# A change to a kernel

A Trainium2 kernel in raw Bass for eight cores. Each change is traced through the code before it is run; then its result is given, and at the end why.

## The inputs

From the reference program:

~~~python
kernel_name = 'mk_seq_postln_d1_jaxref_2048_ff2b0a'
def setup_inputs(seed: int = 0):
    np.random.seed(seed)
    _w = jnp.asarray
    def _L0_attn_setup():
        import jax, jax.numpy as jnp
        import numpy as np
        H = 16
        KVH = 4
        D = 128
        HID = 2048
        EPS = 1e-06
        GROUPS = H // KVH
        def elu_plus_one(x):
            return jax.nn.elu(x) + 1.0
        def _repeat_kv(x, b, s):
            x = x.reshape(b, s, KVH, 1, D)
            x = jnp.broadcast_to(x, (b, s, KVH, GROUPS, D))
            return x.reshape(b, s, H * D)
        def _split_heads(x, b, s, nh):
            return x.reshape(b, s, nh, D).transpose(0, 2, 1, 3)
        key = jax.random.key(seed)
        ks = jax.random.split(key, 8)
        s = 0.02
        return {'hidden_states': jax.random.normal(ks[0], (2, 4096, HID), jnp.float32), 'Wq': jax.random.normal(ks[1], (H * D, HID), jnp.float32) * s, 'bq': jnp.zeros((H * D,), jnp.float32), 'Wk': jax.random.normal(ks[2], (KVH * D, HID), jnp.float32) * s, 'bk': jnp.zeros((KVH * D,), jnp.float32), 'Wv': jax.random.normal(ks[3], (KVH * D, HID), jnp.float32) * s, 'bv': jnp.zeros((KVH * D,), jnp.float32), 'Wo': jax.random.normal(ks[4], (HID, H * D), jnp.float32) * s}
    _L0_attn_in = _L0_attn_setup()
    def _L0_ffn_setup():
        import jax, jax.numpy as jnp
        import numpy as np
        D_MODEL = 2048
        D_FF = 8192
        def absmean_quant(w):
            scale = jnp.mean(jnp.abs(w))
            mask = (jnp.abs(w) >= scale * 0.7).astype(w.dtype)
            return jnp.sign(w) * mask
        key = jax.random.key(seed)
        k_x, k_w1, k_w2 = jax.random.split(key, 3)
        x = jax.random.normal(k_x, (4, 4096, D_MODEL), dtype=jnp.float32)
        w1 = jax.random.normal(k_w1, (D_FF, D_MODEL), dtype=jnp.float32)
        b1 = jnp.zeros((D_FF,), dtype=jnp.float32)
        w2 = jax.random.normal(k_w2, (D_MODEL, D_FF), dtype=jnp.float32)
        b2 = jnp.zeros((D_MODEL,), dtype=jnp.float32)
        return {'x': x, 'w1': w1, 'b1': b1, 'w2': w2, 'b2': b2}
    _L0_ffn_in = _L0_ffn_setup()
    _d = {
        "L0_attn_hidden_states": _L0_attn_in["hidden_states"],
        "L0_attn_Wq": _L0_attn_in["Wq"],
        "L0_attn_bq": _L0_attn_in["bq"],
        "L0_attn_Wk": _L0_attn_in["Wk"],
        "L0_attn_bk": _L0_attn_in["bk"],
        "L0_attn_Wv": _L0_attn_in["Wv"],
        "L0_attn_bv": _L0_attn_in["bv"],
        "L0_attn_Wo": _L0_attn_in["Wo"],
        "L0_ffn_w1": _L0_ffn_in["w1"],
        "L0_ffn_b1": _L0_ffn_in["b1"],
        "L0_ffn_w2": _L0_ffn_in["w2"],
        "L0_ffn_b2": _L0_ffn_in["b2"],
    }
    _x0 = _d["L0_attn_hidden_states"]
    _d["L0_attn_hidden_states"] = jax.random.normal(jax.random.fold_in(jax.random.key(seed), 1), (4, 4096, 2048), dtype=_x0.dtype)
    del _x0
    return _d
~~~

## The kernel

This version passes the check below. Parts that the changes do not touch are left out, as marked.

~~~python
import contextlib
import numpy as np
import concourse.bass as bass
import concourse.mybir as mybir
from concourse.bass_utils import run_bass_kernel_spmd
F32 = mybir.dt.float32
BF16 = mybir.dt.bfloat16
FP8 = mybir.dt.float8e4
AF = mybir.ActivationFunctionType
ALU = mybir.AluOpType
EPS_ATTN = 1e-6
EPS_LN = 1e-5
# ... lines 13 to 16 left out
KB = 1024
# ... lines 18 to 29 left out
NU = 64
# ... lines 31 to 53 left out
WO_BANK = [7, 1, 2, 0]
CL_BANK = [[3, 1, 2, 0], [4, 7, 5, 6], [0, 1, 2, 3], [4, 5, 6, 7]]
F2_BANK = [[4, 5, 6, 7], [0, 1, 2, 3]]
THR1_ITEM = 30
# ... lines 58 to 64 stand in the diff
    es = contextlib.ExitStack()
    def din(name, shape):
        return nc.dram_tensor(name, shape, F32, kind="ExternalInput").ap()
    xb = din("xb", [8, 4, 128, 2048])
    xres = din("xres", [16, 128, 2048])
    wkh = din("wkh", [4, 128, 2048])
# ... lines 71 to 75 left out
    bq = din("bq", [128, 16])
    bk = din("bk", [128, 512])
    bv = din("bv", [128, 512])
    b1 = din("b1", [128, 64])
# ... lines 80 to 95 stand in the diff
    mbf, mbb, mb8 = MB.ap(), MB.bitcast(BF16).ap(), MB.bitcast(FP8).ap()
    mcf, mcb, mc8 = MC.ap(), MC.bitcast(BF16).ap(), MC.bitcast(FP8).ap()
    ident = nc.alloc_sbuf_tensor("ident", [128, 128], BF16).ap()
    kvsb = nc.alloc_sbuf_tensor("kvsb", [128, 512], BF16).ap()
    ksrep = nc.alloc_sbuf_tensor("ksrep", [128, 512], BF16).ap()
    bq_sb = nc.alloc_sbuf_tensor("bq_sb", [128, 16], F32).ap()
    bq1_sb = nc.alloc_sbuf_tensor("bq1_sb", [128, 16], F32).ap()
    b1_sb = nc.alloc_sbuf_tensor("b1_sb", [128, 64], F32).ap()
    stats = nc.alloc_sbuf_tensor("stats", [128, 8 * 24], F32).ap()
# ... lines 105 to 110 stand in the diff
    c_eps_ln = nc.alloc_sbuf_tensor("c_eps_ln", [128, 1], F32).ap()
    PBt = [nc.alloc_psum_tensor(f"PB{i}", [128, 512], F32) for i in range(8)]
    PB = [t.ap() for t in PBt]
# ... lines 114 to 118 left out
    def x_quarter(blk, q):
        base = r3 if blk < 4 else r1
        o = (blk % 4) * 8192 + q * 2048
        return base[:, o:o + 2048]
# ... lines 123 to 126 left out
    def stage(j):
        return maf[:, j * 2048:(j + 1) * 2048] if j < 2 else mbf[:, 0:2048]
# ... lines 129 to 131 left out
    bk1bc, bvbc = mbf[:, 2048:2560], mbf[:, 2560:3072]
# ... lines 133 to 171 left out
        base, o = (rw, 0) if g < 2 else (r1, 0)
        o += ic * 1024 + (g % 2) * 512
        return base[:, o:o + 512]
    def wo_pair(half, pr):
        base, o = (rw, 0) if half == 0 else (r1, 0)
# ... lines 177 to 184 left out
    def zt(i):
        return mcf[:, 2048 + (i % 2) * 512: 2048 + (i % 2 + 1) * 512]
    def w2q_sb(s, g, q):
        if s == 0 and g == 0 and q < W2_PRE:
# ... lines 189 to 194 stand in the diff
        o = (j % 2) * 5120 + i * 1024
        return rw8[:, o:o + 1024]
# ... lines 197 to 199 left out
    def xsum(P, i):
        o = (P * 3 + i) * 4096
        return r1[:, o:o + 4096]
    def tq(u, i):
# ... lines 204 to 212 stand in the diff
    def hid(fc, half):
        if half == 0:
            o = (24576 + fc * 512) if fc < 12 else (fc - 12) * 512 if fc < 60 else 30720 + (fc - 60) * 512
            return r1[:, o:o + 512]
        if fc < 32:
            return rw[:, fc * 512:(fc + 1) * 512]
        return r3[:, 16384 + (fc - 32) * 512: 16384 + (fc - 31) * 512]
    def hid_rows(a, b, half):
# ... lines 221 to 229 stand in the diff
        return stats[:, (c % 8) * 24:(c % 8 + 1) * 24]
    def sem(name):
# ... lines 232 to 240 stand in the diff
    d_wq = sems("d_wq", 3)
    d_wo = sems("d_wo", 2)
    d_yi, d_y, d_x1 = sems("d_yi", 3), sems("d_y", 3), sems("d_x1_", 3)
    d_w2s = sems("d_w2s", 2)
# ... lines 245 to 253 stand in the diff
    (v_init, v_kb, v_sk, v_sv, v_kvev, v_m, v_sq, v_at, v_y, v_bn, v_ag, v_x1, v_xb, v_thr,
     v_b, v_w1, v_w2, v_z, v_bz, v_ln, v_lt, v_bs, v_q, v_wk) = [
        sem(n) for n in ("v_init", "v_kb", "v_sk", "v_sv", "v_kvev", "v_m", "v_sq", "v_at", "v_y",
                         "v_bn", "v_ag", "v_x1", "v_xb", "v_thr", "v_b", "v_w1", "v_w2", "v_z",
                         "v_bz", "v_ln", "v_lt", "v_bs", "v_q", "v_wk")]
    a_e, a_abs, a_eq, a_l, a_r, a_x1T, a_ls, a_rs, a_h, a_c, a_ls2, a_rs2 = [
        sem(n) for n in ("a_e", "a_abs", "a_eq", "a_l", "a_r", "a_x1T", "a_ls", "a_rs", "a_h",
                         "a_c", "a_ls2", "a_rs2")]
    p_id, p_b2, p_bs, p_q = [sem(n) for n in ("p_id", "p_b2", "p_bs", "p_q")]
    M1, M4, M5, M6, M7, M2, M3 = range(1, 8)
    def n_m(u, i):
        return 7 * (u - NU_CL) + i
    C1, C4, C5 = 1, 2, 3
    def n_c(u, i):
        return 3 * (u - NU_CL) + i
    VF1, VF2, VH1, VF, VC21, VH2, VC12, VC22 = range(1, 9)
    def n_q(u, i):
        return 8 * (u - NU_CL) + i
# ... lines 272 to 274 left out
    def n_hs(j):
        return 16 * (j + 1)
    Q5, Q1, Q6, Q7, Q2 = range(1, 6)
    def n_qs(j, i):
        return 5 * (j - NU_CL // 2) + i
# ... lines 280 to 299 left out
    def w2_signal(r):
        return d_s7 if r < W2_PRE else (d_st[0], d_st[1], d_mc)[(r - W2_PRE) % 3]
    def w2_load_no(r):
        if r < W2_PRE:
# ... lines 304 to 323 stand in the diff
            e.dma_start(out=stage(w_slot(i)), in_=w_tile(i)).then_inc(d_st[w_slot(i)], 16)
        for i in range(NW_ATT):
            load_w(i)
# ... lines 327 to 365 left out
        for u in range(NU):
# ... lines 367 to 369 left out
            if u + 2 in PRE2_QUAD:
                load_w2(PRE2_QUAD.index(u + 2))
            if 5 + u < NFC and u >= 1:
                load_w1(4 + u)
        load_w1(NFC - 1)
# ... lines 375 to 431 stand in the diff
        e.memset(ident, 1.0).then_inc(p_id)
        e.wait_ge(p_id, 1)
        e.affine_select(ident, ident, pattern=[[-1, 128]], compare_op=ALU.is_equal, fill=0.0,
                        base=0, channel_multiplier=1).then_inc(p_id)
        for blk in range(1, 8):
            for q in range(4):
                e.dma_start(out=x_quarter(blk, q), in_=xb[blk, q]).then_inc(
# ... lines 439 to 470 left out
        def sum_block(j, i):
            a11, a12 = w_half_block(2 * j, 0), w_half_block(2 * j, 1)
            a21, a22 = w_half_block(2 * j + 1, 0), w_half_block(2 * j + 1, 1)
# ... lines 474 to 478 left out
            else:
# ... lines 480 to 483 left out
                e.tensor_tensor(w_sum(j, k), x, y, op, saturate=False).then_inc(p_q)
        for i in (Q5, Q1, Q6, Q7, Q2):
            sum_block(2, i)
        for u in range(NU_CL, NU):
            j, P = u // 2, u % 2
# ... lines 489 to 543 stand in the diff
            e.wait_ge(v_sv, sc + 1)
            for h in range(4):
                ins = e.matmul(PB[4 + h][:, 0:129], sk_sb(sc)[:, h * 128:(h + 1) * 128],
                               sv_sb(sc)[:, h * 129:(h + 1) * 129],
                               start=(sc == 0), stop=(sc == NSC - 1))
            ins.then_inc(t_kv)
        def quarter(blk, q, w, done):
            for c in range(4):
                if q == 0 and w is wv_sb:
                    e.wait_ge(v_kb, 4 * blk + c + 1)
                elif q == 0 and blk == 1:
                    e.wait_ge(v_sv, c + 1)
                for dc in range(4 * q, 4 * q + 4):
                    ins = e.matmul(PB[c], x_oth(blk, dc)[:, c * 128:(c + 1) * 128], w(dc),
# ... lines 558 to 571 stand in the diff
            quarter(0, q, wv_sb, t_v)
        for q in range(4):
            e.wait_ge(d_xq[q], 16)
# ... lines 575 to 578 left out
        for sc in range(8, NSC):
            blk, cc = sc // 4, sc % 4
# ... lines 581 to 689 left out
        for u in range(NU_CL, NU):
# ... lines 691 to 727 left out
            else:
                e.wait_ge(v_q, n_q(u - 1, VH1))
            product(u, M7, w_sum(j, 3), xsum(P, 2))
            if P == 0:
                e.wait_ge(p_q, n_qs(j, Q2))
            if not first:
                e.wait_ge(v_q, n_q(u - 1, VF))
            product(u, M2, w_sum(j, 4), xblk(P, 0, 0))
# ... lines 736 to 787 stand in the diff
        e.memset(c_eps_at, EPS_ATTN).then_inc(v_init)
        e.memset(c_eps_ln, EPS_LN).then_inc(v_init)
# ... lines 790 to 801 stand in the diff
            if 4 <= sc < 8:
                e.wait_ge(v_sk, sc - 3)
            elif sc >= 10:
                e.wait_ge(v_sk, sc - 1)
            e.tensor_tensor(kb1(sc), PB[bank], bk1bc, ALU.add).then_inc(v_kb)
# ... lines 807 to 966 left out
        for P in range(2):
# ... lines 968 to 1004 left out
        def evict_z(s, g, c):
            i = s * 32 + g * 8 + c
            e.wait_ge(t_z, i + 1)
            e.wait_ge(d_zt[i % 2], 16 * (i // 2 + 1))
            e.tensor_tensor(zt(i), PB[F2_BANK[c // 4][c % 4]], zt(i), ALU.add).then_inc(v_z)
            e.wait_ge(v_z, i + 1)
            e.bn_stats(st(c, g), zt(i)).then_inc(v_bz)
        def aggregate(s):
            e.wait_ge(v_bz, 32 * (s + 1))
            e.wait_ge(a_rs, NCH)
            for c in range(8):
                e.bn_aggr(mv[:, 2 * c:2 * c + 2], st_all(c)).then_inc(v_lt)
        for q in range(W2_PRE, 16):
# ... lines 1018 to 1027 stand in the diff
                for q in range(12, 16):
                    tern_w2(g + 1, q)
                for c in range(4):
# ... lines 1031 to 1065 stand in the diff
            e.wait_ge(d_st[j], N_W[i])
            e.activation(stage(j), stage(j), AF.Abs, accum_out=wsum[:, i:i + 1]).then_inc(a_abs)
# ... lines 1068 to 1072 left out
        for sc in range(NSC):
# ... lines 1074 to 1076 left out
            e.activation(ek(sc), kb1(sc), AF.Exp, bias=c_none).then_inc(a_e)
            for i in w_behind_kv(sc):
                abs_tile(i)
        def inverse(m):
# ... lines 1081 to 1083 left out
            else:
                e.wait_ge(v_sk, NSC)
# ... lines 1086 to 1092 stand in the diff
            if n >= 2:
                e.wait_ge(v_sq, n - 1)
            e.activation(eq(n), PB[n % 3], AF.Exp, bias=bq_sb[:, ic:ic + 1]).then_inc(a_eq)
# ... lines 1096 to 1127 left out
        def rstd_all():
            e.wait_ge(v_lt, 8)
            e.wait_ge(v_x1, NCH)
            e.activation(lnv, mv.rearrange("p (c two) -> p c two", two=2)[:, :, 1], AF.Ln,
                         bias=c_eps_ln).then_inc(a_ls2)
            e.wait_ge(a_ls2, 1)
            e.activation(rstd, lnv, AF.Exp, scale=-0.5).then_inc(a_rs2)
        def load_x1r(s, g, c):
            i = s * 32 + g * 8 + c
            if i == 0:
                for j in range(3):
                    e.wait_ge(d_x1[j], 16 * (6 if j == 0 else 5))
                e.wait_ge(v_thr, N_THR[2])
            if i >= 2:
                e.wait_ge(d_zs[i % 2], n_zst(i - 2))
                e.wait_ge(v_bz, i - 1)
            e.dma_start(out=zt(i), in_=x1s[s * 8 + c, :, g * 512:(g + 1) * 512]).then_inc(d_zt[i % 2], 16)
# ... lines 1145 to 1161 stand in the diff
                gelu(u, th, par, PB[CL_BANK[u][o]])
                if o % 2 == 1:
# ... lines 1164 to 1173 left out
        for u in range(NU_CL, NU):
# ... lines 1175 to 1192 left out
            e.wait_ge(v_q, n_q(u, VF))
            gelu(u, 0, 0, tq(u, 3))
            e.wait_ge(v_q, n_q(u, VC21))
            gelu(u, 0, 1, tq(u, 1))
        store_hid(NU - 1, 0)
        e.wait_ge(v_q, n_q(NU - 1, VC12))
        gelu(NU - 1, 1, 0, tq(NU - 1, 2))
# ... lines 1200 to 1236 stand in the diff
        block.vector(vector_program)
        block.scalar(scalar_program)
# ... lines 1239 to 1265 left out
        b, half = c // 2, c % 2
# ... lines 1267 to 1280 left out
        b, half = c // 2, c % 2
        outp[b, half * 2048:(half + 1) * 2048, :] = res.results[c]["out"]
    return outp
~~~

## The check

Each version is built for the chip and then run in the instruction-level simulator with its race detector on. The run must end, and the outputs must be finite and agree with the reference within bounds. A version can fail by a data race, a semaphore race, a deadlock, NaN or inf, wrong values, a read of memory that it has not written, or a refusal by the build. The simulator fills memory that was never written with NaN and refuses most reads of bytes that still belong to an earlier tile.

## Change 1, to the kernel above

~~~diff
--- before.py
+++ after.py
@@ -58,7 +58,9 @@
 W1_PRE = 4
 PRE_ITEM = [48, 52, 56, 60]
 PRE2_QUAD = [40, 43, 46, 49, 52, 55, 58]
-LN_FIRST = 4
+NV = 8
+NSUM = 16
+SUM_MC = 20
 W2_PRE = 7
 def build_nc():
     nc = bass.Bass("TRN2", target_bir_lowering=False)
@@ -80,16 +82,18 @@
     b2 = din("b2", [128, 2048])
     out = nc.dram_tensor("out", [2048, 2048], F32, kind="ExternalOutput").ap()
     x1s = nc.dram_tensor("x1s", [16, 128, 2048], F32, kind="Internal").ap()
-    hd = nc.dram_tensor("hd", [2, 2, 128, 64 * 512], BF16, kind="Internal").ap()
+    hd = nc.dram_tensor("hd", [2, 128, 64 * 512], BF16, kind="Internal").ap()
+    hdc = nc.dram_tensor("hdc", [2, 4, 128, 64 * 128], BF16, kind="Internal").ap()
+    w2s = nc.dram_tensor("w2s", [2, 5, 128, 32 * 512], FP8, kind="Internal").ap()
     zs = nc.dram_tensor("zs", [16, 128, 2048], F32, kind="Internal").ap()
-    w2qd = nc.dram_tensor("w2qd", [4, 128, 64 * 512], FP8, kind="Internal").ap()
+    w2qd = nc.dram_tensor("w2qd", [4, 128, 64 * 256], BF16, kind="Internal").ap()
     R1 = nc.alloc_sbuf_tensor("R1", [128, 32768], BF16)
     R3 = nc.alloc_sbuf_tensor("R3", [128, 32768], BF16)
     RW = nc.alloc_sbuf_tensor("RW", [128, 16384], BF16)
     MA = nc.alloc_sbuf_tensor("MA", [128, 4096], F32)
     MB = nc.alloc_sbuf_tensor("MB", [128, 4096], F32)
     MC = nc.alloc_sbuf_tensor("MC", [128, 3072], F32)
-    r1, r1f = R1.ap(), R1.bitcast(F32).ap()
+    r1, r1f, r18 = R1.ap(), R1.bitcast(F32).ap(), R1.bitcast(FP8).ap()
     r3, r3f, r38 = R3.ap(), R3.bitcast(F32).ap(), R3.bitcast(FP8).ap()
     rw, rwf, rw8 = RW.ap(), RW.bitcast(F32).ap(), RW.bitcast(FP8).ap()
     maf, mab = MA.ap(), MA.bitcast(BF16).ap()
@@ -105,6 +109,9 @@
     mv = nc.alloc_sbuf_tensor("mv", [128, 16], F32).ap()
     lnv = nc.alloc_sbuf_tensor("lnv", [128, 8], F32).ap()
     rstd = nc.alloc_sbuf_tensor("rstd", [128, 8], F32).ap()
+    mv2 = nc.alloc_sbuf_tensor("mv2", [128, 16], F32).ap()
+    lnv2 = nc.alloc_sbuf_tensor("lnv2", [128, 8], F32).ap()
+    rstd2 = nc.alloc_sbuf_tensor("rstd2", [128, 8], F32).ap()
     thr = nc.alloc_sbuf_tensor("thr", [128, 8], F32).ap()
     c_none = nc.alloc_sbuf_tensor("c_none", [128, 1], F32).ap()
     c_eps_at = nc.alloc_sbuf_tensor("c_eps_at", [128, 1], F32).ap()
@@ -189,6 +196,11 @@
             o = 2 * q * KB if q < 4 else (2 + 2 * q) * KB
             return mb8[:, o:o + 2 * KB]
         return r38[:, q * 2048:(q + 1) * 2048]
+    def w2q_pairs(g, q):
+        if g == 0 and q < W2_PRE:
+            o = q * KB if q < 4 else (1 + q) * KB
+            return mbb[:, o:o + KB]
+        return r3[:, q * 1024:(q + 1) * 1024]
     def w_half_block(fc, hf):
         return w1q_sb(fc)[:, hf * 1024:(hf + 1) * 1024]
     def w_sum(j, i):
@@ -204,9 +216,11 @@
         o = 2560 + ((u % 2) * 4 + i) * 512
         return rwf[:, o:o + 512]
     def hb(P, half, par):
-        base, o = (rw, 13312) if P == 0 else (r1, 30720)
-        o += half * 1024 + par * 512
-        return base[:, o:o + 512]
+        if P == 1:
+            v = hb_half(1, half).rearrange("p (c two s) -> p c two s", c=4, two=2)
+            return v[:, :, par, :]
+        o = 13312 + half * 1024 + par * 512
+        return rw[:, o:o + 512]
     def hb_half(P, half):
         base, o = (rw, 13312) if P == 0 else (r1, 30720)
         return base[:, o + half * 1024: o + (half + 1) * 1024]
@@ -221,9 +235,36 @@
         base, o = (r1, (24576 + a * 512) if a < 12 else (a - 12) * 512 if a < 60 else 30720) if half == 0 else (
             (rw, a * 512) if a < 32 else (r3, 16384 + (a - 32) * 512))
         return base[:, o:o + (b - a) * 512]
-    def zre(c):
-        return stage(c % 3)
-    zbuf = stage
+    zre = mbf[:, 0:2048]
+    def w_blk(i):
+        if i == 1:
+            return r18[:, 0:16 * KB]
+        base, o = {2: (rw8, 0), 3: (r38, 0), 4: (rw8, 16), 5: (r38, 32), 6: (r38, 16), 7: (r38, 48)}[i]
+        return base[:, o * KB:(o + 16) * KB]
+    def h_slot(k):
+        if k < 6:
+            return r1[:, 8192 + k * 4096: 8192 + (k + 1) * 4096]
+        return mbb[:, 4096:8192] if k == 6 else mcb[:, 0:4096]
+    H_SLOT = [(2, 5, 6, 3, 0, 1, 4, 7)]
+    for v in range(1, NV):
+        p = H_SLOT[-1]
+        H_SLOT.append((p[1], p[4], p[5], p[2], p[7], p[0], p[3], p[6]))
+    def h_op(v, i):
+        return h_slot(H_SLOT[v][i - 1])
+    def z_sum(v, half, j):
+        o = half * 2048 + (v % 2 if v < 4 else 1) * 1024 + j * 512
+        return maf[:, o:o + 512]
+    def z_pair(v, half):
+        o = half * 2048 + (v % 2 if v < 4 else 1) * 1024
+        return maf[:, o:o + 1024]
+    def z_row(half):
+        return maf[:, half * 2048:(half + 1) * 2048]
+    def sum_in(n, l, k):
+        o = (n % 2) * 4 * KB + (2 * l + k) * KB
+        return mb8[:, o:o + KB]
+    def sum_out(n, k):
+        o = ((5 * n + k) % 4) * KB
+        return mb8[:, 10 * KB + o: 11 * KB + o] if n < SUM_MC else mc8[:, 8 * KB + o: 9 * KB + o]
     def st(c, g):
         return stats[:, (c % 8) * 24 + g * 6:(c % 8) * 24 + (g + 1) * 6]
     def st_all(c):
@@ -232,9 +273,9 @@
         return es.enter_context(nc.semaphore(name))
     def sems(name, n):
         return [sem(f"{name}{i}") for i in range(n)]
-    d_bq, d_b1, d_bk, d_bv, d_b2 = [sem(n) for n in ("d_bq", "d_b1", "d_bk", "d_bv", "d_b2")]
-    d_wk, d_wv, d_x0, d_xq = sems("d_wk", 4), sems("d_wv", 4), sems("d_x0_", 4), sems("d_xq", 4)
-    d_x = sems("d_x", 8)
+    d_con, d_b2 = sem("d_con"), sem("d_b2")
+    d_wk0, d_kx, d_wv, d_xq = sem("d_wk0"), sems("d_kx", 4), sems("d_wv", 4), sems("d_xq", 4)
+    d_x = {blk: sem(f"d_x{blk}") for blk in range(2, 8)}
     d_st = sems("d_st", 3)
     d_h = sems("d_h", 3)
     d_s7, d_mc = sem("d_s7"), sem("d_mc")
@@ -245,9 +286,10 @@
     d_hs = sems("d_hs", 4)
     d_ha, d_hb = sems("d_ha", 4), sems("d_hb", 4)
     d_zt, d_zs = sems("d_zt", 2), sems("d_zs", 2)
-    d_zl, d_o1, d_zb, d_o2 = sems("d_zl", 3), sems("d_o1_", 3), sems("d_zb", 3), sems("d_o2_", 3)
-    d_w2l = sems("d_w2l", 4)
-    d_o3 = sem("d_o3")
+    d_zl, d_o1, d_o2 = sem("d_zl"), sem("d_o1"), sems("d_o2_", 2)
+    d_sr, d_sw = sems("d_sr", 2), sems("d_sw", 4)
+    d_wl, d_xr, d_zo = sems("d_wl", 7), sems("d_xr", 4), sems("d_zo", 2)
+    v_ln2 = sem("v_ln2")
     t_k, t_v, t_kv, t_q, t_n, t_qk, t_wo, t_tr, t_thr, t_cl, t_m, t_w2, t_z = [
         sem(n) for n in ("t_k", "t_v", "t_kv", "t_q", "t_n", "t_qk", "t_wo", "t_tr", "t_thr",
                          "t_cl", "t_m", "t_w2", "t_z")]
@@ -304,20 +346,34 @@
             return 16 * (r + 1)
         j = (r - W2_PRE) % 3
         return 16 * ((N_ST[j] + 32 if j < 2 else 0) + (r - W2_PRE) // 3 + 1)
+    G5, G2, G1, G4, G3, G7, G6 = range(1, 8)
+    A11, A12, A22, A21 = range(4)
+    F_LAST = {G5: 2, G2: 4, G1: 6, G4: 8, G3: 10, G7: 11, G6: 12}
+    def n_f(v, i):
+        return n_m(NU - 1, M3) + 7 * v + i
+    def n_v(v, k):
+        return n_q(NU - 1, VC22) + 12 * v + k
+    S5, D12, S2, S1, D21 = range(1, 6)
+    def n_s(v, k):
+        return 8 + 5 * v + k
+    def n_sw(n, r):
+        return 16 * len(range(r, 5 * n, 4))
+    def f_bank(v, i):
+        return (7 * v + i + 3) % 8
     def n_zst(i):
         return 16 * (i // 2 + 1)
     def sync_program(e):
-        e.dma_start(out=stage(0), in_=wkh[0]).then_inc(d_wk[0], 16)
-        e.dma_start(out=bk1bc, in_=bk).then_inc(d_bk, 16)
-        e.dma_start(out=bvbc, in_=bv).then_inc(d_bv, 16)
-        e.dma_start(out=bq_sb, in_=bq).then_inc(d_bq, 16)
-        e.dma_start(out=b1_sb, in_=b1).then_inc(d_b1, 16)
+        e.dma_start(out=stage(0), in_=wkh[0]).then_inc(d_wk0, 16)
+        e.dma_start(out=bk1bc, in_=bk).then_inc(d_con, 16)
+        e.dma_start(out=bvbc, in_=bv).then_inc(d_con, 16)
+        e.dma_start(out=bq_sb, in_=bq).then_inc(d_con, 16)
+        e.dma_start(out=b1_sb, in_=b1).then_inc(d_con, 16)
         e.wait_ge(v_sk, 8)
         e.wait_ge(t_kv, 8)
-        def load_hid(P, half, a, b, signal):
-            e.wait_ge(d_hs[2 * P + half], n_hs((b - 1) // 2))
+        def load_hid(half, a, b, signal):
+            e.wait_ge(d_hs[half], n_hs((b - 1) // 2))
             e.dma_start(out=hid_rows(a, b, half),
-                        in_=hd[P, half, :, a * 512:b * 512]).then_inc(signal, 16)
+                        in_=hd[half, :, a * 512:b * 512]).then_inc(signal, 16)
         def load_w(i):
             if W_PREV[i] >= 0:
                 e.wait_ge(a_abs, W_PREV[i] + 1)
@@ -375,57 +431,94 @@
         load_w2(W2_PRE)
         load_w2(W2_PRE + 1)
         e.wait_ge(v_w2, W2_PRE)
-        load_hid(0, 0, 0, 12, d_ha[0])
+        load_hid(0, 0, 12, d_ha[0])
         e.wait_ge(t_m, n_m(62, M3))
-        load_hid(0, 0, 12, 36, d_ha[1])
+        load_hid(0, 12, 36, d_ha[1])
         e.wait_ge(t_m, n_m(63, M3))
         for r in range(W2_PRE + 2, W2_PRE + 5):
             load_w2(r)
-        load_hid(0, 0, 36, 60, d_ha[2])
+        load_hid(0, 36, 60, d_ha[2])
         for r in range(W2_PRE + 5, 15):
             load_w2(r)
         e.wait_ge(d_hs[2], n_hs(31))
         e.wait_ge(d_hs[3], n_hs(31))
-        load_hid(0, 0, 60, 64, d_ha[3])
+        load_hid(0, 60, 64, d_ha[3])
         e.wait_ge(v_q, n_q(63, VC22))
         e.wait_ge(a_h, n_h(63, H22))
         e.wait_ge(d_hs[1], n_hs(31))
-        load_hid(0, 1, 0, 16, d_hb[0])
+        load_hid(1, 0, 16, d_hb[0])
         load_w2(15)
         for i in range(1, 4):
             load_w2(15 + i)
-            load_hid(0, 1, 16 * i, 16 * i + 16, d_hb[i])
+            load_hid(1, 16 * i, 16 * i + 16, d_hb[i])
         for r in range(19, 64):
             load_w2(r)
+        def load_h(v, k):
+            half, kk = (0, 0, 1, 1)[k], (0, 1, 1, 0)[k]
+            dst = h_op(v, {A11: G3, A12: G7, A22: G4, A21: G6}[k])
+            e.dma_start(out=dst, in_=hdc[half, v % 4, :, kk * 4096:(kk + 1) * 4096]).then_inc(d_ha[k], 16)
+        def load_w(gp, i):
+            if i == G5:
+                src = w2qd[2 * gp + 1, :, 8192:16384]
+            elif i == G2:
+                src = w2qd[2 * gp, :, 0:8192]
+            else:
+                src = w2s[gp, {G1: 0, G4: 1, G3: 2, G6: 3, G7: 4}[i]]
+            dst = {G5: r1, G2: rw}[i][:, 0:8192] if i in (G5, G2) else w_blk(i)
+            e.dma_start(out=dst, in_=src).then_inc(d_wl[i - 1], 16)
         e.wait_ge(t_z, 28)
-        load_hid(1, 0, 0, 12, d_ha[0])
-        load_hid(1, 0, 12, 36, d_ha[1])
-        load_hid(1, 0, 36, 60, d_ha[2])
-        load_hid(1, 0, 60, 64, d_ha[3])
-        def reload_w2(g, qt):
-            if qt < 3:
-                e.wait_ge(t_w2, 15 * (3 + g) + 4 * (qt + 1))
-            else:
-                e.wait_ge(t_z, 8 * (4 + g))
-            e.dma_start(out=r38[:, qt * 8192:(qt + 1) * 8192],
-                        in_=w2qd[g, :, qt * 8192:(qt + 1) * 8192]).then_inc(d_w2l[qt], 16)
+        for k in (A11, A12, A22, A21):
+            load_h(0, k)
         e.wait_ge(d_w2s[0], 16 * 32)
         e.wait_ge(d_w2s[1], 16 * 32)
-        for qt in range(4):
-            reload_w2(0, qt)
-        for i in range(4):
-            load_hid(1, 1, 16 * i, 16 * i + 16, d_hb[i])
-        for g in range(1, 4):
-            for qt in range(4):
-                reload_w2(g, qt)
-        for j in range(3):
-            e.wait_ge(d_o2[j], 16 * (3 if j < 2 else 2))
-        e.wait_ge(d_o3, 16)
+        load_w(0, G5)
+        e.wait_ge(t_w2, 45 + 4)
+        load_w(0, G2)
+        for r in range(4):
+            e.wait_ge(d_sw[r], n_sw(NSUM, r))
+        e.wait_ge(t_w2, 45 + 8)
+        load_w(0, G1)
+        load_w(0, G4)
+        e.wait_ge(t_w2, 45 + 12)
+        load_w(0, G3)
+        e.wait_ge(t_z, 32)
+        load_w(0, G7)
+        load_w(0, G6)
+        for v in range(1, NV):
+            if v == 1:
+                e.wait_ge(v_w2, 64)
+            else:
+                e.wait_ge(t_m, n_f(v - 2, G6))
+            load_h(v, A11)
+            e.wait_ge(t_m, n_f(v - 1, G5))
+            load_h(v, A12)
+            if v == 4:
+                load_w(1, G5)
+                e.wait_ge(t_m, n_f(3, G2))
+                load_w(1, G2)
+            e.wait_ge(t_m, n_f(v - 1, G1))
+            load_h(v, A22)
+            e.wait_ge(t_m, n_f(v - 1, G4))
+            e.wait_ge(v_bs, n_s(v - 1, D21))
+            load_h(v, A21)
+            if v == 4:
+                for r in range(4):
+                    e.wait_ge(d_sw[r], n_sw(2 * NSUM, r))
+                load_w(1, G1)
+                load_w(1, G4)
+                for i in (G3, G7, G6):
+                    e.wait_ge(t_m, n_f(3, i))
+                    load_w(1, i)
+        e.wait_ge(v_ln2, 9)
+        e.dma_start(out=out[1920:2048, 1024:2048], in_=z_row(1)[:, 1024:2048]).then_inc(d_o2[1], 16)
+        e.wait_ge(d_o2[0], 16 * 4)
+        e.wait_ge(d_o2[1], 16 * 5)
+        e.wait_ge(d_o1, 16 * 8)
     def gpsimd_program(e):
         for q in range(4):
             if q >= 1:
-                e.dma_start(out=rw[:, q * 2048:(q + 1) * 2048], in_=wkh[q]).then_inc(d_wk[q], 16)
-            e.dma_start(out=x_quarter(0, q), in_=xb[0, q]).then_inc(d_x0[q], 16)
+                e.dma_start(out=rw[:, q * 2048:(q + 1) * 2048], in_=wkh[q]).then_inc(d_kx[q], 16)
+            e.dma_start(out=x_quarter(0, q), in_=xb[0, q]).then_inc(d_kx[q], 16)
         for q in range(4):
             e.dma_start(out=rw[:, 8192 + q * 2048: 8192 + (q + 1) * 2048],
                         in_=wvh[q]).then_inc(d_wv[q], 16)
@@ -489,55 +582,47 @@
             if j + 1 < 32:
                 for i in (Q5,) if P == 0 else (Q1, Q6, Q7, Q2):
                     sum_block(j + 1, i)
-        def store_w2(g, q):
-            e.wait_ge(v_w2, g * 16 + q + 1)
-            e.dma_start(out=w2qd[g, :, q * 2048:(q + 1) * 2048],
-                        in_=w2q_sb(0, g, q)).then_inc(d_w2s[g % 2], 16)
-        def store_z(s, g, c):
-            i = s * 32 + g * 8 + c
-            e.wait_ge(v_z, i + 1)
-            e.dma_start(out=zs[s * 8 + c, :, g * 512:(g + 1) * 512], in_=zt(i)).then_inc(d_zs[i % 2], 16)
-        for q in range(16):
-            store_w2(0, q)
-        for c in range(4):
-            store_z(0, 0, c)
-        for g in range(4):
-            if g < 3:
-                for q in range(12):
-                    store_w2(g + 1, q)
-            for c in range(4, 8):
-                store_z(0, g, c)
-            if g < 3:
-                for q in range(12, 16):
-                    store_w2(g + 1, q)
-                for c in range(4):
-                    store_z(0, g + 1, c)
-        e.wait_ge(d_zs[0], 16 * 16)
-        e.wait_ge(d_zs[1], 16 * 16)
-        e.wait_ge(d_w2s[0], 16 * 32)
-        e.wait_ge(d_w2s[1], 16 * 32)
-        e.wait_ge(t_z, 32)
-        for c in range(3):
-            e.dma_start(out=zre(c), in_=zs[c]).then_inc(d_zl[c], 16)
+        def load_piece(n):
+            gp, p = n // NSUM, n % NSUM
+            if p == 0:
+                for r in range(2):
+                    e.wait_ge(d_w2s[r], 256 * (gp + 1))
+            for l in range(2):
+                src = w2qd[2 * gp + l].rearrange("p (k c) -> p k c", k=2)[:, :, p * 512:(p + 1) * 512]
+                o = (n % 2) * 2 * KB + l * KB
+                e.dma_start(out=mbb[:, o:o + KB].rearrange("p (k c) -> p k c", k=2),
+                            in_=src).then_inc(d_sr[n % 2], 16)
+        e.wait_ge(t_z, 8)
+        load_piece(0)
+        load_piece(1)
+        for n in range(2 * NSUM):
+            gp, p = n // NSUM, n % NSUM
+            b11, b12, b21, b22 = sum_in(n, 0, 0), sum_in(n, 1, 0), sum_in(n, 0, 1), sum_in(n, 1, 1)
+            e.wait_ge(d_sr[n % 2], 32 * (n // 2 + 1))
+            if n == SUM_MC:
+                e.wait_ge(d_zs[0], 16 * 16)
+                e.wait_ge(d_zs[1], 16 * 16)
+            for k, (x, y, op) in enumerate(((b11, b22, ALU.add), (b21, b11, ALU.subtract),
+                                            (b12, b22, ALU.subtract), (b11, b12, ALU.add),
+                                            (b21, b22, ALU.add))):
+                m = 5 * n + k
+                if m >= 4:
+                    e.wait_ge(d_sw[m % 4], 16 * (m // 4))
+                e.tensor_tensor(sum_out(n, k), x, y, op, saturate=False).then_inc(p_q)
+                e.wait_ge(p_q, n_qs(31, Q2) + m + 1)
+                e.dma_start(out=w2s[gp, k, :, p * 1024:(p + 1) * 1024],
+                            in_=sum_out(n, k)).then_inc(d_sw[m % 4], 16)
+            if n + 2 < 2 * NSUM:
+                load_piece(n + 2)
         for c in range(8):
+            if c >= 1:
+                e.wait_ge(d_o1, 16 * c)
+            else:
+                for r in range(2):
+                    e.wait_ge(d_zs[r], 16 * 16)
+            e.dma_start(out=zre, in_=zs[c]).then_inc(d_zl, 16)
             e.wait_ge(v_ln, c + 1)
-            e.dma_start(out=out[c * 128:(c + 1) * 128, :], in_=zre(c)).then_inc(d_o1[c % 3], 16)
-            if c + 3 < 8:
-                e.wait_ge(d_o1[c % 3], 16 * (c // 3 + 1))
-                e.dma_start(out=zre(c + 3), in_=zs[c + 3]).then_inc(d_zl[c % 3], 16)
-            if c == LN_FIRST - 1:
-                for k in range(4):
-                    store_z(1, 0, k)
-        for k in range(4, 8):
-            store_z(1, 0, k)
-        for g in range(1, 3):
-            for c in range(8):
-                store_z(1, g, c)
-        for c in range(8):
-            e.wait_ge(v_ln, 8 + c + 1)
-            n = 2048 if c < 7 else 1024
-            e.dma_start(out=out[1024 + c * 128: 1024 + (c + 1) * 128, 0:n],
-                        in_=zbuf(c % 3)[:, 0:n]).then_inc(d_o2[c % 3], 16)
+            e.dma_start(out=out[c * 128:(c + 1) * 128, :], in_=zre).then_inc(d_o1, 16)
     def tensor_program(e):
         def kv_products(sc):
             e.wait_ge(v_sk, sc + 1)
@@ -558,14 +643,11 @@
                                    start=(dc == 0), stop=(dc == 15))
                 if q == 3:
                     ins.then_inc(done)
-        e.wait_ge(d_wk[1], 16)
-        e.wait_ge(d_x0[1], 16)
+        e.wait_ge(d_kx[1], 32)
         for q in range(4):
             if q == 0:
                 e.wait_ge(v_wk, 1)
-            else:
-                e.wait_ge(d_wk[q], 16)
-            e.wait_ge(d_x0[q], 16)
+            e.wait_ge(d_kx[q], 32 if q else 16)
             quarter(0, q, wk_sb, t_k)
         for q in range(4):
             e.wait_ge(d_wv[q], 16)
@@ -736,52 +818,53 @@
             if not first:
                 e.wait_ge(v_q, n_q(u - 1, VH2))
             product(u, M3, w_half_block(2 * j, 0), xblk(P, 0, 1))
-        for s in range(2):
-            for g in range(4 if s == 0 else 3):
-                for P in range(2):
-                    p = s * 8 + 2 * g + P
-                    for q in range(16):
-                        if P == 0:
-                            if s == 0:
-                                e.wait_ge(v_w2, g * 16 + q + 1)
-                            elif q % 4 == 0:
-                                e.wait_ge(d_w2l[q // 4], 16 * (g + 1))
-                        if g == 0 and P == 0 and q in (0, 3, 9, 15):
-                            e.wait_ge(d_ha[(0, 3, 9, 15).index(q)], 16 * (s + 1))
-                        if g == 0 and P == 1 and q % 4 == 0:
-                            e.wait_ge(d_hb[q // 4], 16 * (s + 1))
-                        for j in range(4):
-                            fc = 4 * q + j
-                            for cc in range(4):
-                                if fc == 0:
-                                    if p >= 2:
-                                        e.wait_ge(v_z, 4 * (p - 2) + cc + 1)
-                                    elif p == 0:
-                                        e.wait_ge(a_c, n_c(63, C5))
-                                        e.wait_ge(v_q, n_q(63, VF2) if cc else n_q(62, VC22))
-                                    elif cc == 0:
-                                        e.wait_ge(v_q, n_q(63, VC22))
-                                ins = e.matmul(PB[F2_BANK[P][cc]], hid(fc, P)[:, cc * 128:(cc + 1) * 128],
-                                               w2q_sb(s, g, q)[:, j * 512:(j + 1) * 512],
-                                               start=(fc == 0), stop=(fc == 63))
-                                if fc == 63:
-                                    ins.then_inc(t_z)
-                        if P == 1 and q < 15:
-                            ins.then_inc(t_w2)
-        for c in range(8):
-            e.wait_ge(v_z, 48 + c + 1)
-            for q in range(16):
-                if c == 0 and q % 4 == 0:
-                    e.wait_ge(d_w2l[q // 4], 16 * 4)
-                for j in range(4):
-                    fc = 4 * q + j
-                    ins = e.matmul(PB[F2_BANK[c // 4][c % 4]],
-                                   hid(fc, c // 4)[:, (c % 4) * 128:(c % 4 + 1) * 128],
-                                   w2q_sb(1, 3, q)[:, j * 512:(j + 1) * 512],
-                                   start=(fc == 0), stop=(fc == 63))
-            ins.then_inc(t_z)
+        for g in range(4):
+            for P in range(2):
+                p = 2 * g + P
+                for q in range(16):
+                    if P == 0:
+                        e.wait_ge(v_w2, g * 16 + q + 1)
+                    if g == 0 and P == 0 and q in (0, 3, 9, 15):
+                        e.wait_ge(d_ha[(0, 3, 9, 15).index(q)], 16)
+                    if g == 0 and P == 1 and q % 4 == 0:
+                        e.wait_ge(d_hb[q // 4], 16)
+                    for j in range(4):
+                        fc = 4 * q + j
+                        for cc in range(4):
+                            if fc == 0:
+                                if p >= 2:
+                                    e.wait_ge(v_z, 4 * (p - 2) + cc + 1)
+                                elif p == 0:
+                                    e.wait_ge(a_c, n_c(63, C5))
+                                    e.wait_ge(v_q, n_q(63, VF2) if cc else n_q(62, VC22))
+                                elif cc == 0:
+                                    e.wait_ge(v_q, n_q(63, VC22))
+                            ins = e.matmul(PB[F2_BANK[P][cc]], hid(fc, P)[:, cc * 128:(cc + 1) * 128],
+                                           w2q_sb(0, g, q)[:, j * 512:(j + 1) * 512],
+                                           start=(fc == 0), stop=(fc == 63))
+                            if fc == 63:
+                                ins.then_inc(t_z)
+                    if P == 1 and q < 15:
+                        ins.then_inc(t_w2)
+        for v in range(NV):
+            for i in range(1, 8):
+                m = 7 * v + i - 1
+                if m < 8:
+                    e.wait_ge(v_z, 25 + m)
+                else:
+                    e.wait_ge(v_q, n_v((m - 8) // 7, F_LAST[(m - 8) % 7 + 1]))
+                if v % 4 == 0:
+                    e.wait_ge(d_wl[i - 1], 16 * (v // 4 + 1))
+                if i in (G4, G3):
+                    e.wait_ge(d_ha[A22 if i == G4 else A11], 16 * (v + 2))
+                else:
+                    e.wait_ge(v_bs, n_s(v, {G5: S5, G2: S2, G1: S1, G7: D12, G6: D21}[i]))
+                for f in range(32):
+                    ins = e.matmul(PB[f_bank(v, i)], h_op(v, i)[:, f * 128:(f + 1) * 128],
+                                   w_blk(i)[:, f * 512:(f + 1) * 512], start=(f == 0), stop=(f == 31))
+                ins.then_inc(t_m)
     def vector_program(e):
-        e.wait_ge(d_wk[0], 16)
+        e.wait_ge(d_wk0, 16)
         e.tensor_copy(rw[:, 0:2048], stage(0)).then_inc(v_wk)
         e.wait_ge(v_wk, 1)
         e.memset(c_none, -1.0).then_inc(v_init)
@@ -790,12 +873,12 @@
         e.memset(ones, 1.0).then_inc(v_init)
         for sc in (0, 1, 2, 3, 8, 9):
             e.memset(sv_sb(sc), 1.0).then_inc(v_init)
-        e.wait_ge(d_bk, 16)
+        e.wait_ge(d_con, 64)
         e.tensor_scalar(bk1bc, bk1bc, 1.0, None, ALU.add).then_inc(v_init)
-        e.wait_ge(d_bq, 16)
+        e.wait_ge(d_con, 64)
         e.tensor_scalar(bq1_sb, bq_sb, 1.0, None, ALU.add).then_inc(v_init)
         e.wait_ge(v_init, 12)
-        e.wait_ge(d_bv, 16)
+        e.wait_ge(d_con, 64)
         bv3 = bvbc.rearrange("p (h e) -> p h e", h=4)
         def add_bk(sc, bank):
             e.wait_ge(t_k, sc + 1)
@@ -1018,10 +1101,39 @@
             tern_w2(0, q)
         for c in range(4):
             evict_z(0, 0, c)
+        def h_sums(v, which):
+            a11, a12, a22, a21 = [h_op(v, i) for i in (G3, G7, G4, G6)]
+            for k in which:
+                e.wait_ge(v_bs, n_s(v, k) - 1)
+                if k == S5:
+                    e.wait_ge(d_ha[A11], 16 * (v + 2))
+                    e.wait_ge(d_ha[A12], 16 * (v + 2))
+                    if v >= 1:
+                        e.wait_ge(t_m, n_f(v - 1, G2))
+                    e.tensor_tensor(h_op(v, G5), a11, a12, ALU.add).then_inc(v_bs)
+                elif k == D12:
+                    e.wait_ge(d_ha[A22], 16 * (v + 2))
+                    e.tensor_tensor(a12, a12, a22, ALU.subtract).then_inc(v_bs)
+                elif k == S2:
+                    e.wait_ge(d_ha[A21], 16 * (v + 2))
+                    if v >= 1:
+                        e.wait_ge(t_m, n_f(v - 1, G3))
+                    e.tensor_tensor(h_op(v, G2), a21, a22, ALU.add).then_inc(v_bs)
+                elif k == S1:
+                    if v >= 1:
+                        e.wait_ge(t_m, n_f(v - 1, G7))
+                    else:
+                        for r in range(4):
+                            e.wait_ge(d_sw[r], n_sw(SUM_MC, r))
+                    e.tensor_tensor(h_op(v, G1), a11, a22, ALU.add).then_inc(v_bs)
+                else:
+                    e.tensor_tensor(a21, a21, a11, ALU.subtract).then_inc(v_bs)
         for g in range(4):
             if g < 3:
                 for q in range(12):
                     tern_w2(g + 1, q)
+            else:
+                h_sums(0, (S5, D12, S2, S1, D21))
             for c in range(4, 8):
                 evict_z(0, g, c)
             if g < 3:
@@ -1031,35 +1143,79 @@
                     evict_z(0, g + 1, c)
         aggregate(0)
         e.wait_ge(v_lt, 8)
-        e.wait_ge(a_rs2, 1)
-        for c in range(8):
-            e.wait_ge(d_zl[c % 3], 16 * (c // 3 + 1))
-            e.tensor_scalar(zre(c), zre(c), mv[:, 2 * c:2 * c + 1], rstd[:, c:c + 1],
+        def add(v, k, half, j, i, before, op=ALU.add):
+            z = z_sum(v, half, j)
+            if before:
+                e.wait_ge(v_q, n_v(v, before))
+            if op == ALU.add:
+                e.tensor_tensor(z, PB[f_bank(v, i)], z, op).then_inc(v_q)
+            else:
+                e.tensor_tensor(z, z, PB[f_bank(v, i)], op).then_inc(v_q)
+        def stats_of(v, k, half, j):
+            e.wait_ge(v_q, n_v(v, k))
+            e.bn_stats(st(half * 4 + v % 4, 2 * (v // 4) + j), z_sum(v, half, j)).then_inc(v_bz)
+        def wait_z(v, half):
+            if v < 4:
+                e.wait_ge(d_xr[2 * half + v % 2], 16 * (v // 2 + 1))
+            else:
+                e.wait_ge(d_xr[2 * half], 32 * (v - 2))
+        def finish(v, half):
+            c, n = half * 4 + v % 4, 2 * (v - 4) + half
+            e.wait_ge(v_bz, 32 + 4 * v + 3 + half)
+            e.bn_aggr(mv2[:, 2 * c:2 * c + 2], st_all(c)).then_inc(v_lt)
+            e.wait_ge(v_lt, 8 + n + 1)
+            e.wait_ge(a_rs2, 2 + n)
+            for o, w in ((0, 2048),) if n < 7 else ((0, 1024), (1024, 1024)):
+                zh = z_row(half)[:, o:o + w]
+                e.tensor_scalar(zh, zh, mv2[:, 2 * c:2 * c + 1], rstd2[:, c:c + 1],
+                                ALU.subtract, ALU.mult).then_inc(v_ln2)
+        def first_ln(c):
+            if c == 0:
+                e.wait_ge(a_rs2, 1)
+            e.wait_ge(d_zl, 16 * (c + 1))
+            e.tensor_scalar(zre, zre, mv[:, 2 * c:2 * c + 1], rstd[:, c:c + 1],
                             ALU.subtract, ALU.mult).then_inc(v_ln)
-            if c == LN_FIRST - 1:
-                for k in range(4):
-                    evict_z(1, 0, k)
-        for k in range(4, 8):
-            evict_z(1, 0, k)
-        for g in range(1, 3):
-            for c in range(8):
-                evict_z(1, g, c)
-        for c in range(8):
-            i = 56 + c
-            e.wait_ge(t_z, i + 1)
-            e.wait_ge(d_zb[c % 3], 32 * (c // 3 + 1))
-            zg = zbuf(c % 3)[:, 1536:2048]
-            e.tensor_tensor(zg, PB[F2_BANK[c // 4][c % 4]], zg, ALU.add).then_inc(v_z)
-            e.wait_ge(v_z, i + 1)
-            e.bn_stats(st(c, 3), zg).then_inc(v_bz)
-            e.wait_ge(v_bz, i + 1)
-            e.bn_aggr(mv[:, 2 * c:2 * c + 2], st_all(c)).then_inc(v_lt)
-            e.wait_ge(v_lt, 8 + c + 1)
-            e.wait_ge(a_rs2, 2 + c)
-            for o, n in ((0, 2048),) if c < 7 else ((0, 1024), (1024, 1024)):
-                zh = zbuf(c % 3)[:, o:o + n]
-                e.tensor_scalar(zh, zh, mv[:, 2 * c:2 * c + 1], rstd[:, c:c + 1],
-                                ALU.subtract, ALU.mult).then_inc(v_ln)
+        for v in range(NV):
+            nxt = v + 1 < NV
+            for half in range(2):
+                wait_z(v, half)
+            e.wait_ge(t_m, n_f(v, G5))
+            add(v, 1, 0, 0, G5, 0, ALU.subtract)
+            add(v, 2, 0, 1, G5, 0)
+            e.wait_ge(t_m, n_f(v, G2))
+            add(v, 3, 1, 0, G2, 0)
+            add(v, 4, 1, 1, G2, 0, ALU.subtract)
+            if nxt:
+                h_sums(v + 1, (S5, D12))
+            if v >= 4:
+                first_ln(2 * (v - 4))
+            e.wait_ge(t_m, n_f(v, G1))
+            add(v, 5, 0, 0, G1, 1)
+            add(v, 6, 1, 1, G1, 4)
+            e.wait_ge(t_m, n_f(v, G4))
+            add(v, 7, 0, 0, G4, 5)
+            add(v, 8, 1, 0, G4, 3)
+            stats_of(v, 8, 1, 0)
+            e.wait_ge(t_m, n_f(v, G3))
+            add(v, 9, 0, 1, G3, 2)
+            add(v, 10, 1, 1, G3, 6)
+            stats_of(v, 9, 0, 1)
+            if v >= 4:
+                first_ln(2 * (v - 4) + 1)
+            if nxt:
+                h_sums(v + 1, (S2,))
+            e.wait_ge(t_m, n_f(v, G7))
+            add(v, 11, 0, 0, G7, 7)
+            stats_of(v, 11, 0, 0)
+            if v >= 4:
+                finish(v, 0)
+            if nxt:
+                h_sums(v + 1, (S1, D21))
+            e.wait_ge(t_m, n_f(v, G6))
+            add(v, 12, 1, 1, G6, 10)
+            stats_of(v, 12, 1, 1)
+            if v >= 4:
+                finish(v, 1)
     def scalar_program(e):
         def abs_tile(i):
             j = w_slot(i)
@@ -1086,7 +1242,7 @@
             e.activation(rn(m), PB[5 + m % 2], AF.Ln, bias=c_eps_at).then_inc(a_l)
             e.wait_ge(a_l, m + 1)
             e.activation(rn(m), rn(m), AF.Exp, scale=-1.0).then_inc(a_r)
-        e.wait_ge(d_bq, 16)
+        e.wait_ge(d_con, 64)
         e.wait_ge(v_sk, NSC)
         for n, (ic, t) in enumerate(QORD):
             e.wait_ge(t_q, n + 1)
@@ -1145,17 +1301,23 @@
         def store_hid(u, half):
             j, P = u // 2, u % 2
             e.wait_ge(a_h, n_h(u, H21 if half == 0 else H22))
-            e.dma_start(out=hd[P, half, :, 2 * j * 512:(2 * j + 2) * 512],
-                        in_=hb_half(P, half)).then_inc(d_hs[2 * P + half], 16)
+            if P == 0:
+                e.dma_start(out=hd[half, :, 2 * j * 512:(2 * j + 2) * 512],
+                            in_=hb_half(P, half)).then_inc(d_hs[half], 16)
+            else:
+                e.dma_start(out=hdc[half, :, :, 2 * j * 128:(2 * j + 2) * 128].rearrange("c p f -> p c f"),
+                            in_=hb_half(P, half).rearrange("p (c f) -> p c f", c=4)).then_inc(d_hs[2 + half], 16)
         def gelu(u, half, par, src):
             j, P = u // 2, u % 2
             if j == 0 and P == 1:
                 e.wait_ge(p_b2, NCH)
             if j >= 1 and par == 0:
                 e.wait_ge(d_hs[2 * P + half], n_hs(j - 1))
+            if P == 1:
+                src = src.rearrange("p (c s) -> p c s", c=4)
             e.activation(hb(P, half, par), src, AF.Gelu,
                          bias=b1_sb[:, 2 * j + par:2 * j + par + 1]).then_inc(a_h)
-        e.wait_ge(d_b1, 16)
+        e.wait_ge(d_con, 64)
         for u in range(NU_CL):
             for o, (th, par) in enumerate(((0, 0), (0, 1), (1, 0), (1, 1))):
                 e.wait_ge(t_cl, 4 * u + o + 1)
@@ -1200,37 +1362,79 @@
         e.wait_ge(v_q, n_q(NU - 1, VC22))
         gelu(NU - 1, 1, 1, tq(NU - 1, 0))
         store_hid(NU - 1, 1)
+        def store_w2(g, q):
+            e.wait_ge(v_w2, g * 16 + q + 1)
+            e.dma_start(out=w2qd[g, :, q * 1024:(q + 1) * 1024],
+                        in_=w2q_pairs(g, q)).then_inc(d_w2s[g % 2], 16)
+        def store_z(g, c):
+            i = g * 8 + c
+            e.wait_ge(v_z, i + 1)
+            e.dma_start(out=zs[c, :, g * 512:(g + 1) * 512], in_=zt(i)).then_inc(d_zs[i % 2], 16)
+        def turn_z(g, a):
+            for c in range(a, a + 4, 2):
+                store_z(g, c)
+                store_z(g, c + 1)
+                for i in range(g * 8 + c + 2, g * 8 + c + 4):
+                    if i < 32:
+                        load_x1r(0, i // 8, i % 8)
+        def load_xr(v, half):
+            if v < 2:
+                e.wait_ge(v_w2, 64)
+            else:
+                e.wait_ge(d_zo[half], 16 * (v - 1))
+                e.wait_ge(v_bz, 32 + 4 * (v - 2) + 3 + half)
+            e.dma_start(out=z_pair(v, half),
+                        in_=x1s[8 + half * 4 + v, :, 0:1024]).then_inc(d_xr[2 * half + v % 2], 16)
+        def load_xg(v, half):
+            c = 8 + half * 4 + v % 4
+            if v == 4:
+                e.wait_ge(d_zo[half], 16 * 4)
+                e.wait_ge(v_bz, 32 + 4 * 3 + 3 + half)
+            else:
+                e.wait_ge(d_o2[half], 16 * (v - 4))
+            e.dma_start(out=z_row(half)[:, 0:1024], in_=zs[c, :, 0:1024]).then_inc(d_xr[2 * half], 16)
+            e.dma_start(out=z_row(half)[:, 1024:2048], in_=x1s[c, :, 1024:2048]).then_inc(d_xr[2 * half], 16)
+        load_x1r(0, 0, 0)
+        load_x1r(0, 0, 1)
+        for q in range(16):
+            store_w2(0, q)
+        turn_z(0, 0)
         for g in range(4):
-            for c in range(8):
-                load_x1r(0, g, c)
+            if g < 3:
+                for q in range(12):
+                    store_w2(g + 1, q)
+            else:
+                for v in range(2):
+                    for half in range(2):
+                        load_xr(v, half)
+            turn_z(g, 4)
+            if g < 3:
+                for q in range(12, 16):
+                    store_w2(g + 1, q)
+                turn_z(g + 1, 0)
         rstd_all()
-        for g in range(3):
-            for c in range(8):
-                load_x1r(1, g, c)
-        for c in range(8):
-            if c == 0:
-                e.wait_ge(d_zs[0], 16 * 28)
-                e.wait_ge(d_zs[1], 16 * 28)
-                for j in range(3):
-                    e.wait_ge(d_o1[j], 16 * (3 if j < 2 else 2))
-            if c < 3:
-                e.dma_start(out=zbuf(c % 3)[:, 0:1536], in_=zs[8 + c, :, 0:1536]).then_inc(d_zb[c % 3], 16)
-                e.dma_start(out=zbuf(c % 3)[:, 1536:2048],
-                            in_=x1s[8 + c, :, 1536:2048]).then_inc(d_zb[c % 3], 16)
-        for c in range(8):
-            e.wait_ge(v_lt, 8 + c + 1)
-            e.wait_ge(v_ln, 8)
-            e.activation(lnv[:, c:c + 1], mv[:, 2 * c + 1:2 * c + 2], AF.Ln, bias=c_eps_ln).then_inc(a_ls2)
-            e.wait_ge(a_ls2, 2 + c)
-            e.activation(rstd[:, c:c + 1], lnv[:, c:c + 1], AF.Exp, scale=-0.5).then_inc(a_rs2)
-            if c + 3 < 8:
-                n = c + 3
-                e.wait_ge(d_o2[c % 3], 16 * (c // 3 + 1))
-                e.dma_start(out=zbuf(n % 3)[:, 0:1536], in_=zs[8 + n, :, 0:1536]).then_inc(d_zb[n % 3], 16)
-                e.dma_start(out=zbuf(n % 3)[:, 1536:2048],
-                            in_=x1s[8 + n, :, 1536:2048]).then_inc(d_zb[n % 3], 16)
-        e.wait_ge(v_ln, 17)
-        e.dma_start(out=out[1920:2048, 1024:2048], in_=zbuf(1)[:, 1024:2048]).then_inc(d_o3, 16)
+        for v in range(4):
+            for half in range(2):
+                e.wait_ge(v_q, n_v(v, 11 + half))
+                e.dma_start(out=zs[8 + half * 4 + v, :, 0:1024],
+                            in_=z_pair(v, half)).then_inc(d_zo[half], 16)
+                if v < 2:
+                    load_xr(v + 2, half)
+                elif v == 3:
+                    load_xg(4, half)
+        for v in range(4, NV):
+            for half in range(2):
+                c, n = half * 4 + v % 4, 2 * (v - 4) + half
+                e.wait_ge(v_lt, 8 + n + 1)
+                e.activation(lnv2[:, c:c + 1], mv2[:, 2 * c + 1:2 * c + 2], AF.Ln, bias=c_eps_ln).then_inc(a_ls2)
+                e.wait_ge(a_ls2, 2 + n)
+                e.activation(rstd2[:, c:c + 1], lnv2[:, c:c + 1], AF.Exp, scale=-0.5).then_inc(a_rs2)
+                e.wait_ge(v_ln2, n + 1)
+                w = 2048 if n < 7 else 1024
+                e.dma_start(out=out[1024 + c * 128: 1024 + (c + 1) * 128, 0:w],
+                            in_=z_row(half)[:, 0:w]).then_inc(d_o2[half], 16)
+                if v + 1 < NV:
+                    load_xg(v + 1, half)
     with nc.Block() as block:
         block.sync(sync_program)
         block.gpsimd(gpsimd_program)
~~~

### Trace

1. Hunks in order.
- Constants: LN_FIRST goes; NV=8, NSUM=16, SUM_MC=20 arrive.
- DRAM: `hd` halves, `hdc` and `w2s` are new, `w2qd` becomes bf16 pairs.
- SBUF: `mv2`, `lnv2`, `rstd2`; views `w2q_pairs`, `hb`, `zre`, `w_blk`, `h_slot`, `z_sum`, `sum_in`, `sum_out`.
- Semaphores: `d_con`, `d_kx`, `d_sr`, `d_sw`, `d_wl`, `d_xr`, `d_zo`, `v_ln2`.
- Sync: loads of halves and weight blocks for the new Strassen-like phase.
- GpSimd: weight sums, first layer-norm DMAs. Its w2/z stores move to scalar.
- Tensor: seven products per v over rotating banks. Vector: `h_sums`, accumulations, `finish`. Scalar: stores, `turn_z`, `load_xr`, `load_xg`.

2. Merged start semaphores. `d_con` receives four DMAs, and every waiter asks for 64, the full sum. `d_kx[0]` has one DMA and is waited at 16; `d_kx[1..3]` have two and are waited at 32. No partial count is used. The blk 1 increment of the x loop is left out.

3. `w2qd` layout. One g holds 64*512 fp8 = 32768 bytes = 16384 bf16. `load_piece` splits it into k=2 halves of 8192 bf16 and takes 512 per piece, 16 pieces. It lands at bytes (n%2)*4K + l*2K + k*1K, and `sum_in` reads (n%2)*4K+(2l+k)*1K. The views agree. `d_sr` gains 32 per piece, and the wait is 32*(n//2+1). Reloading n+2 follows `e.wait_ge(p_q, ...)` on the last sum of n, which closes the reuse.

4. MB before the sums. Preloaded w2 quads of g=0 sit at bytes 0..8K and 10..16K. `e.wait_ge(t_z, 8)` covers both P groups' matmuls of g=0; `d_w2s[0] >= 256` covers their 16 stores, and gp=1 asks for 512. Could g=2 stores fill the 256? The tern code that would order them is left out; the printed lines do not decide it.

5. `d_sw`. Sum m waits 16*(m//4) on `d_sw[m%4]`, so stores on one semaphore are serial. `n_sw(20,r)`=16*25 on each. Sync's and vector's thresholds are therefore exact.

6. h slots. v=0: G5→2, G2→5, G1→6, G4→3, G3→0, G7→1, G6→4, free 7. v=1: G5→5, G2→0, G1→1, G4→6, G3→7, G7→2, G6→3, free 4.
- S5(1) writes slot 5 after t_m G2(0).
- A12(1) goes to slot 2 after G5(0), A22(1) to slot 6 after G1(0), A21(1) to slot 3 after G4(0).
- S2(1) writes slot 0 after G3(0), S1(1) slot 1 after G7(0).
- A11(2) goes to slot 4 after G6(0).
Each wait names the former reader. S1(0) writes slot 6 (MB 8..16K) after `n_sw(SUM_MC, r)`, covering `sum_out` at 10..14K.

7. Weight blocks. G2 overwrites rw elements 0..8192 (fc 0..15) at t_w2 49, G4 rw 8192.. at 53, G1 r38 0..16K (quads 0..7) at 53, G3 r38 32..48K (fc 32..47) at 57, G7 and G6 at t_z 32. All match. R1 targets wait t_z 28, the end of g=3, P=0.

8. Banks. f_bank(0,G5)=4 and waits v_z 25, the eviction of F2_BANK[0][0]=4; m=7 is v=1, G5, bank 3, and waits v_z 32. m=8 takes bank 4 again and waits F_LAST[G5]=2. Closed.

9. Can the queues lock up? Vector blocks in h_sums(0) at S1 until sums n<20 are stored, before evicting z 28..31. GpSimd waits for `d_zs` only at n=20, after those stores are issued. `d_w2s` 512 comes from scalar stores issued before turn_z(3,0). No cycle there. PE G1(v) needs S1(v), issued during v-1; A22(v+1) then needs only G1(v). No cycle there either.

10. MA counts. d_xr[2*half] gains 16 for v=0 and v=2, then 32 for v=4: 64 = 32*(4-2). v=5 gives 96. `load_xr` and `load_xg` wait both `d_zo` and `v_bz`: the store and the bn_stats reader are both covered. Output: d_o2[0] reaches 64, d_o2[1] 80, as waited.

11. `sum_out` for n>=20 moves to mc8 8K..12K, which is `zt`: even zt at 8..10K, odd at 10..12K. The guard is `d_zs[0] >= 256` and `d_zs[1] >= 256`. Who else reads zt? In `evict_z`, `e.bn_stats(st(c, g), zt(i)).then_inc(v_bz)` follows the v_z add. Scalar's store of i=31 waits only `v_z >= 32`, so it runs beside bn_stats(31). Does a completed store imply bn_stats(31) finished?

12. Follow what reaches GpSimd. Scalar's last load, load_x1r(31), waited `v_bz >= 30`; store 31 adds v_z 32. Hence d_zs carries v_bz 30 at most by explicit wait; v_z 32 follows bn_stats(30) in vector queue order, but bn_stats(31) is issued after that add and only v_bz 32 reports it. At n=20, k=2, m=102: offset (102%4)*1K=2K, so bytes 10..11K, inside zt(31) at 10..12K. Before m=102 GpSimd waits `d_sw[2] >= 16*25` and its own p_q, neither from vector's bn_stats; the S1 waits run the other way. `d_sr` is its own loads. The first vector signal after bn_stats(31), v_lt or v_ln, reaches GpSimd only in the c loop after n=31.

13. So GpSimd's write of sum_out(20,2), and m=103 at 11..12K, is unordered with vector's read of zt(31). The Trainium skill's architecture page says engines run in parallel and synchronize only through semaphores, and unsynced access to the same memory is a hazard. The DMA round trip normally leaves bn_stats ahead, so values would likely be right; the order is simply not expressed. `load_x1r`, guarding the same buffer, has both `d_zs` and `v_bz`.

14. Weighing: counts, slots, banks and queue order hold where printed. The one missing edge is v_bz 32 before sum_out enters MC, on every schedule unordered. The forecast is a data race on zt(31); the doubt is whether the detector judges by order or by actual overlap.

Verdict before the run: it fails with a data race (chance of passing: 24 in 100).

### Result

The version failed with a semaphore race.

~~~text
SemaphoreRace: SP (I-724) increments semaphore 149:d_ha0 from 32 to 48 and is not ordered after DVE (I-5304)'s wait for it >= 32, which can be met by SP (I-702) (incremented it to 32) and also by this update: on hardware the wait may pass after either.
~~~

## Trying a fix

Semaphore d_ha0 gains 16 from load_hid, 16 from load_h(0, A11), then 16 from load_h(1, A11): SP's I-702 makes 32 and I-724 makes 48. DVE's I-5304 is the wait for 32 in S5 of h_sums(0). Change 1's `e.wait_ge(v_w2, 64)` before load_h(1, A11) reports only the last ternary quad, whose signal precedes h_sums(0). Nothing orders I-724 after that wait or after I-702's completion. load_h(2, A11) repeats the slip: t_m of G6(0) depends on neither S5(1)'s wait nor the load it counts. A repair is to issue each load only after the same semaphore's earlier loads have landed. One wait inside load_h, 16 * (v + 1), serves every v, S5 and G3 alike. Separately, step 12's missing v_bz 32 is added before SUM_MC's writes.

~~~diff
--- before.py
+++ after.py
@@ -457,4 +457,5 @@
             half, kk = (0, 0, 1, 1)[k], (0, 1, 1, 0)[k]
             dst = h_op(v, {A11: G3, A12: G7, A22: G4, A21: G6}[k])
+            e.wait_ge(d_ha[k], 16 * (v + 1))
             e.dma_start(out=dst, in_=hdc[half, v % 4, :, kk * 4096:(kk + 1) * 4096]).then_inc(d_ha[k], 16)
         def load_w(gp, i):
@@ -601,4 +602,5 @@
             e.wait_ge(d_sr[n % 2], 32 * (n // 2 + 1))
             if n == SUM_MC:
+                e.wait_ge(v_bz, 32)
                 e.wait_ge(d_zs[0], 16 * 16)
                 e.wait_ge(d_zs[1], 16 * 16)
~~~

Before load_h(v, k), the semaphore has exactly 16 * (v + 1) from load_hid and the earlier loads, all issued by SP itself, so the wait cannot deadlock and orders the next increment after the counted ones. Pool's wait for v_bz 32 comes after the stores S1(0) needs, so no cycle forms. The remaining risk is a fault in the long later phase or in left-out ternary waits that this message hid. Chance of passing: 66 in 100.

The patched version passed the check.

The pass confirms that the `d_ha` waits close the reported race. The patch cures it, though it was not run on a chip. Its `d_ha` wait adds order only between successive A11 loads; for A12, A22, A21 and for v=0 the new wait adds no order, as existing waits already follow the earlier landings. Order after DVE's and PE's waits would also do. The `v_bz` hunk mends step 12's edge, but no run tested it alone.

## Why change 1 failed

For a wait for at least a count, an increment that it did not count is safe if ordered after the wait, or after the increments that the wait counted; it races only if ordered after neither.

Before the change, PE alone waited on `d_ha`, and the second `load_hid` on each semaphore came after `t_z >= 28`, which follows PE's waits for 16. Change 1 added further totals and DVE waits, and from v=1 on its A11 loads have no such edge.

On a chip, the Trainium skill's DMA page says two in-flight DMAs on one semaphore can fill a count early. Nothing printed in the failing version orders A11(0)'s landing before A11(1)'s issue, but much PE work normally lies between, so actual harm is unclear.

The trace in hindsight. Step 6 followed the slots of `load_h` and closed with "Each wait names the former reader", but checked memory only; it never counted `d_ha`, and its A11 line starts at v=2, skipping A11(1) into slot 7. Steps 2, 5 and 10 counted other semaphores. Assumed unchecked: that a safe destination slot makes the shared counter safe. Writing the totals of `d_ha[A11]` beside `if v == 1: e.wait_ge(v_w2, 64)`, and noting that `tern_w2(3, 15)` precedes `h_sums(0, ...)`, would have shown it. Step 14's "counts ... hold where printed" is therefore false, and so is its "The one missing edge". Step 10's "wait both `d_zo` and `v_bz`" is too broad: `load_xr` for v < 2 waits only for `v_w2`, and `load_xg` for v > 4 only for `d_o2`, whose store follows `v_ln2` and so the `bn_stats`. That slip has no part in the failure.

The missing edge of steps 11 to 13 stands by the code: GpSimd's writes of `sum_out` into that buffer at n=20 had no order after the last `bn_stats` on `zt(31)`. The message does not report it; the patched version supplies it with `e.wait_ge(v_bz, 32)`.

To carry over. When successive DMA loads reuse one semaphore, write out its totals and check for every wait on an earlier total that each new load's increment is ordered after that wait, or after the increments that it counts, separately from whether the load's destination is free.
